# A change to a kernel

A Trainium2 kernel in raw Bass. Each change is traced through the code before it is run; then its result is given, and at the end why.

## The inputs

From the reference program:

~~~python
kernel_name = 'mk_xattn_ffn_d2_seqx_r4_ba8db4'
~~~

The reference program's inputs, by name, type and shape:

~~~text
x: float32 [4, 512, 512]
ctx_2048: float32 [4, 512, 512]
mask_Bx1xS2_ff0: float32 [4, 1, 512]
L0_ffn_Wsh_up: float32 [2, 512, 256]
L0_ffn_Wsh_down: float32 [2, 256, 512]
L0_ffn_Wrt_up: float32 [16, 512, 256]
L0_ffn_Wrt_down: float32 [16, 256, 512]
L0_ffn_W_router: float32 [512, 16]
L1_xattn_Wq: float32 [512, 2048]
L1_xattn_Wk: float32 [512, 2048]
L1_xattn_Wv: float32 [512, 2048]
L1_xattn_Wo: float32 [2048, 512]
L1_ffn_W1: float32 [2048, 512]
L1_ffn_W2: float32 [512, 2048]
L1_ffn_W3: float32 [2048, 512]
~~~

## The kernel

This version passes the check below. Parts that the changes do not touch are left out, as marked.

~~~python
from contextlib import ExitStack
import concourse.bass as bass
from concourse import mybir
F32 = mybir.dt.float32
F32R = mybir.dt.float32r
BF16 = mybir.dt.bfloat16
U32 = mybir.dt.uint32
I32 = mybir.dt.int32
ALU = mybir.AluOpType
ACT = mybir.ActivationFunctionType
AX = mybir.AxisListType
P = 128
B, S, D = 4, 512, 512
KD = D // P
TB = S // P
NT = B * TB
EPS = 1e-5
RSQRT_BITS = 0x5F375A86
FP8_MAX = 448.0
FP8_AMAX_EPS = 1e-12
FP8_MIN_NORMAL = 2.0 ** -6
ROUND_MAGIC = 1.5 * 2.0 ** 20
EXPONENT_BITS = 0x7F800000
E_SH, E_RT, DE = 2, 16, 256
E_ALL = E_SH + E_RT
KE = DE // P
K_TOP = 2
NSLOT = (K_TOP * B * S + E_RT * (P - 1)) // P
XG_RING, Y_RING, RAW_RING, STORE_LAG = 3, 3, 4, 6
H, HD = 16, 128
PAIRS = B // 2
FH = 2048
GH = 256
KG = GH // P
NG = FH // GH
W2_COLS = 64
W2_CHUNKS = D // W2_COLS
W2_EARLY = 2
def three_pass(pe, out, w_hi, w_lo, x_hi, x_lo, k_tiles):
    for k in range(k_tiles):
        for j, (w, x) in enumerate(((w_hi, x_hi), (w_hi, x_lo), (w_lo, x_hi))):
            ins = pe.matmul(out, w(k), x(k), start=(k == 0 and j == 0), stop=(k == k_tiles - 1 and j == 2))
    return ins
def f32(ap):
    return ap.bitcast(F32)
class Alloc:
    def __init__(self, nc, ctx, tag):
        self.nc, self.ctx, self.tag, self.sems = nc, ctx, tag, []
    def sb(self, name, shape, dt=F32):
        return self.ctx.enter_context(self.nc.sbuf_tensor(f"{self.tag}_{name}", [P] + shape, dt))
    def ps(self, name, shape, dt=F32):
        return self.ctx.enter_context(self.nc.psum_tensor(f"{self.tag}_{name}", [P] + shape, dt))
    def sem(self, name):
        self.sems.append(self.nc.alloc_semaphore(f"{self.tag}_{name}"))
        return self.sems[-1]
class RowStats:
    def __init__(self, nc, ctx, x_res):
        sb = lambda name, shape, dt=F32: ctx.enter_context(nc.sbuf_tensor(name, [P] + shape, dt))
        self.x_res = x_res
        self.raw = sb("row_stats", [NT, 6])
        self.mean_var = sb("mean_var", [NT, 2])
        self.rstd = sb("rstd", [NT])
        self.bits = sb("rstd_bits", [NT], U32)
        self.root = sb("rstd_root", [NT])
        self.work = sb("rstd_work", [NT])
        self.chain = ctx.enter_context(nc.semaphore("row_stats_chain"))
        self.links = 0
    def link(self, dve, ins):
        self.links += 1
        ins.then_inc(self.chain, 1)
        dve.wait_ge(self.chain, self.links)
    def read(self, dve, g):
        for j in range(TB * g, TB * (g + 1)):
            ins = dve.bn_stats(self.raw[:, j, :], self.x_res[:, j, :])
        self.link(dve, ins)
    def read_tile(self, dve, j, last):
        ins = dve.bn_stats(self.raw[:, j, :], self.x_res[:, j, :])
        if last:
            self.link(dve, ins)
    def finish(self, dve, g, n):
        link = lambda ins: self.link(dve, ins)
        tiles = slice(TB * g, TB * (g + n))
        bits, root, work = self.bits[:, tiles], self.root[:, tiles], self.work[:, tiles]
        for j in range(TB * g, TB * (g + n)):
            ins = dve.bn_aggr(self.mean_var[:, j, :], self.raw[:, j, :])
        link(ins)
        var = self.mean_var[:, tiles, 1]
        link(dve.tensor_scalar(var, var, EPS, None, ALU.add))
        link(dve.tensor_scalar(bits, var.bitcast(U32), 1, None, ALU.logical_shift_right))
        link(dve.tensor_scalar(root.bitcast(U32), bits, -1.0, float(RSQRT_BITS), ALU.mult, ALU.add))
        for step in range(4):
            out = self.rstd[:, tiles] if step == 3 else root
            link(dve.scalar_tensor_tensor(out=work, in0=root, scalar=-0.5, in1=root, op0=ALU.mult, op1=ALU.mult))
            link(dve.tensor_tensor(work, work, var, ALU.mult))
            link(dve.scalar_tensor_tensor(out=out, in0=work, scalar=1.5, in1=root, op0=ALU.add, op1=ALU.mult))
    def compute(self, dve, g, n=1):
        for batch in range(g, g + n):
            self.read(dve, batch)
        self.finish(dve, g, n)
class RawWeights:
    def __init__(self, nc, ctx, shapes, slices):
        self.slices = slices
        self.raw = {n: ctx.enter_context(nc.sbuf_tensor(f"w{n}_raw", [P] + shape, F32)) for n, shape in shapes.items()}
        self.loaded = {n: ctx.enter_context(nc.semaphore(f"w{n}_in")) for n in shapes}
    def load(self, sp, n, index):
        src = self.slices[n]
        sp.dma_start(self.raw[n][:], src[index] if isinstance(index, int) else src[bass.ds(index, 1)]
                     ).then_inc(self.loaded[n], 16)
class LayerNorm:
    def __init__(self, al, stats, ident, banks, later_banks=None, keep=False, other_banks=()):
        self.stats, self.ident, self.banks, self.later_banks = stats, ident, banks, later_banks or banks
        self.other_banks = dict(other_banks)
        self.keep = keep
        self.xn = al.sb("ln_xn", [NT if keep else TB, D])
        self.xn_ready = al.sem("ln_xn_ready")
        self.turned = al.sem("ln_turned")
        self.hi_ready = al.sem("ln_hi_ready")
        self.lo_ready = al.sem("ln_lo_ready")
    def bank(self, nth, j):
        banks = self.all_banks(nth)
        return banks[j % len(banks)]
    def all_banks(self, nth):
        return self.other_banks.get(nth) or (self.later_banks if nth else self.banks)
    def row(self, nth, j):
        return TB * nth + j if self.keep else j
    def vector_norm(self, dve, g, nth):
        if nth > 0 and not self.keep:
            dve.wait_ge(self.turned, TB * nth)
        for j in range(TB):
            i = TB * g + j
            dve.tensor_scalar(self.xn[:, self.row(nth, j), :], self.stats.x_res[:, i, :], self.stats.mean_var[:, i, 0:1],
                              self.stats.rstd[:, i:i + 1], ALU.subtract, ALU.mult).then_inc(self.xn_ready, 1)
    def tensor_turn(self, pe, nth, tiles=range(TB), bank_free=None, banks_free=None):
        if banks_free:
            banks_free()
        for j in tiles:
            n = TB * nth + j
            pe.wait_ge(self.xn_ready, n + 1)
            if bank_free:
                bank_free(j)
            size = len(self.all_banks(nth))
            if j >= size:
                pe.wait_ge(self.lo_ready, n - size + 1)
            for k in range(KD):
                ins = pe.transpose(self.bank(nth, j)[:, k * P:(k + 1) * P], self.xn[:, self.row(nth, j), k * P:(k + 1) * P],
                                   self.ident[:, :])
            ins.then_inc(self.turned, 1)
    def scalar_hi(self, act, nth, xT_hi, slot, tiles=range(TB)):
        for j in tiles:
            act.wait_ge(self.turned, TB * nth + j + 1)
            c = (TB * slot + j) * P
            act.activation(xT_hi[:, :, c:c + P], self.bank(nth, j)[:, :].rearrange("p (k t) -> p k t", k=KD),
                           ACT.Copy).then_inc(self.hi_ready, 1)
    def vector_lo(self, dve, nth, xT_hi, xT_lo, slot, tiles=range(TB)):
        for j in tiles:
            dve.wait_ge(self.hi_ready, TB * nth + j + 1)
            c = (TB * slot + j) * P
            dve.tensor_tensor(xT_lo[:, :, c:c + P], self.bank(nth, j)[:, :].rearrange("p (k t) -> p k t", k=KD),
                              f32(xT_hi[:, :, c:c + P]), ALU.subtract).then_inc(self.lo_ready, 1)
def batch_product_phase(nc, x, ctx_in, bias, consts, x_res, ident, stats):
    with ExitStack() as ctx:
        al = Alloc(nc, ctx, "a")
        raw = al.sb("ctx_raw", [NT, D])
        xn = al.sb("xn", [NT, D])
        scaled = al.sb("scaled", [2, TB, D])
        power = al.sb("power", [2, TB, D])
        lifted = al.sb("lifted", [2, TB, D])
        neg_mean = al.sb("neg_mean", [NT])
        cq = al.sb("cq", [2, TB, D], BF16)
        xqT = al.sb("xqT", [2, KD, S], BF16)
        bias_bc = al.sb("bias_bc", [B, D])
        lower_ident = al.sb("lower_ident", [P])
        amax_parts = al.sb("amax_parts", [2, B])
        amax = al.sb("amax", [2])
        amax_all = al.sb("amax_all", [2])
        inv_amax = al.sb("inv_amax", [2])
        scale = al.sb("scale", [2])
        unscale = al.sb("unscale", [2])
        banks = [al.ps(f"out{t}", [D]) for t in range(TB)]
        turn = [al.ps(f"turn{t}", [KD * P]) for t in range(TB)]
        x_in = [al.sem(f"x_in{g}") for g in range(B)]
        c_in = [al.sem(f"c_in{g}") for g in range(B)]
        const_in = al.sem("const_in")
        bias_in = al.sem("bias_in")
        const_ready = al.sem("const_ready")
        chain = al.sem("chain")
        neg_mean_ready = al.sem("neg_mean_ready")
        centred = al.sem("centred")
        xn_ready = al.sem("xn_ready")
        xn_last = al.sem("xn_last")
        biased = al.sem("biased")
        amax_ready = al.sem("amax_ready")
        amax_over = al.sem("amax_over")
        scale_ready = al.sem("scale_ready")
        scaled_ready = al.sem("scaled_ready")
        lifted_ready = al.sem("lifted_ready")
        c_ready = al.sem("c_ready")
        x_ready = al.sem("x_ready")
        turned = al.sem("turned")
        turned_out = al.sem("turned_out")
        product = al.sem("product")
        added = al.sem("added")
        block = ctx.enter_context(nc.Block())
        tiles = lambda a, g: a[g].rearrange("(t p) d -> p t d", p=P)
        BIAS_ORDER = [B - 1, *range(B - 1)]
        @block.sync
        def _(sp):
            for g in range(B):
                sp.dma_start(x_res[:, TB * g:TB * g + TB, :], tiles(x, g)).then_inc(x_in[g], 16)
            for g in range(B):
                sp.dma_start(raw[:, TB * g:TB * g + TB, :], tiles(ctx_in, g)).then_inc(c_in[g], 16)
            sp.dma_start(ident[:, :], consts[0]).then_inc(const_in, 16)
            for b in range(B):
                sp.dma_start(bias_bc[:, b, :], bias[b].partition_broadcast(P)).then_inc(bias_in, 16)
        @block.gpsimd
        def _(pool):
            pool.wait_ge(bias_in, 16 * B)
            for b in BIAS_ORDER:
                pool.wait_ge(*((xn_ready, b + 1) if b + 1 < B else (xn_last, 1)))
                for t in range(TB):
                    x_tile = x_res[:, TB * b + t, :]
                    ins = pool.tensor_tensor(x_tile, x_tile, bias_bc[:, b, :], ALU.add)
                ins.then_inc(biased, 1)
            pool.wait_ge(amax_ready, 1)
            nc.gpsimd.partition_all_reduce(amax_all[:, :], amax[:, :], P,
                                           bass.bass_isa.ReduceOp.max).then_inc(amax_over, 1)
        @block.scalar
        def _(act):
            act.wait_ge(neg_mean_ready, 1)
            for g in range(B - 1):
                batch = range(TB * g, TB * g + TB)
                for i in batch:
                    ins = act.activation(xn[:, i, :], x_res[:, i, :], ACT.Identity, bias=neg_mean[:, i:i + 1])
                ins.then_inc(centred, 1)
                act.wait_ge(centred, g + 1)
                for i in batch:
                    ins = act.activation(xn[:, i, :], xn[:, i, :], ACT.Copy, scale=stats.rstd[:, i:i + 1])
                ins.then_inc(xn_ready, 1)
            act.wait_ge(const_in, 16)
            act.activation(lower_ident[:, :], ident[:, :], ACT.Copy, scale=-ROUND_MAGIC).then_inc(const_ready, 1)
            act.wait_ge(scale_ready, 1)
            def scale_group(n, src, which):
                if n >= 2:
                    act.wait_ge(lifted_ready, n - 1)
                act.activation(scaled[:, n % 2], src, ACT.Copy,
                               scale=scale[:, which:which + 1]).then_inc(scaled_ready, 1)
            scale_group(0, xn[:, 0:TB, :], 0)
            scale_group(1, raw[:, 0:TB, :], 1)
            for b in range(B):
                if b + 1 < B:
                    scale_group(2 * b + 2, xn[:, TB * b + TB:TB * b + 2 * TB, :], 0)
                    scale_group(2 * b + 3, raw[:, TB * b + TB:TB * b + 2 * TB, :], 1)
                if b > 1:
                    act.wait_ge(product, TB * (b - 1))
                for t in range(TB):
                    act.wait_ge(turned, TB * b + t + 1)
                    act.activation(xqT[:, b % 2, :, t * P:(t + 1) * P], turn[t].rearrange("p (k t) -> p k t", k=KD),
                                   ACT.Copy).then_inc(turned_out, 1)
        @block.vector
        def _(dve):
            links = [0]
            def link(ins):
                links[0] += 1
                ins.then_inc(chain, 1)
                dve.wait_ge(chain, links[0])
            def batch_amax(which, values, g):
                return dve.tensor_reduce(amax_parts[:, which, g:g + 1], values[:, TB * g:TB * g + TB, :], AX.XY,
                                         ALU.max, apply_absolute_value=True)
            for g in range(B):
                dve.wait_ge(x_in[g], 16)
                stats.read(dve, g)
            stats.finish(dve, 0, B)
            dve.tensor_scalar(neg_mean[:, :], stats.mean_var[:, :, 0], -1.0, None, ALU.mult).then_inc(neg_mean_ready, 1)
            for i in range(TB * (B - 1), TB * B):
                ins = dve.tensor_scalar(xn[:, i, :], x_res[:, i, :], stats.mean_var[:, i, 0:1],
                                        stats.rstd[:, i:i + 1], ALU.subtract, ALU.mult)
            ins.then_inc(xn_last, 1)
            for g in range(B):
                dve.wait_ge(c_in[g], 16)
                batch_amax(1, raw, g)
            dve.wait_ge(xn_last, 1)
            batch_amax(0, xn, B - 1)
            for g in range(B - 1):
                dve.wait_ge(xn_ready, g + 1)
                ins = batch_amax(0, xn, g)
            link(ins)
            dve.tensor_reduce(amax[:, :], amax_parts[:, :, :], AX.X, ALU.max).then_inc(amax_ready, 1)
            dve.wait_ge(amax_over, 1)
            link(dve.tensor_scalar(amax[:, :], amax_all[:, :], FP8_AMAX_EPS, None, ALU.max))
            link(dve.reciprocal(inv_amax[:, :], amax[:, :]))
            dve.tensor_scalar(scale[:, :], inv_amax[:, :], FP8_MAX, None, ALU.mult).then_inc(scale_ready, 1)
            dve.wait_ge(scale_ready, 1)
            link(dve.tensor_tensor(unscale[:, 0:1], scale[:, 0:1], scale[:, 1:2], ALU.mult))
            link(dve.reciprocal(unscale[:, 1:2], unscale[:, 0:1]))
            def lift(n):
                y, m = scaled[:, n % 2], power[:, n % 2]
                dve.wait_ge(scaled_ready, n + 1)
                if n >= 2 and n % 2 == 0:
                    dve.wait_ge(turned, TB * (n // 2))
                link(dve.tensor_scalar(m.bitcast(U32), y.bitcast(U32), EXPONENT_BITS, None, ALU.bitwise_and))
                link(dve.tensor_scalar(m, m, FP8_MIN_NORMAL, None, ALU.max))
                dve.scalar_tensor_tensor(out=lifted[:, n % 2], in0=m, scalar=ROUND_MAGIC, in1=y, op0=ALU.mult,
                                         op1=ALU.add).then_inc(lifted_ready, 1)
            def lower_c(b):
                q = cq[:, b % 2]
                dve.wait_ge(lifted_ready, 2 * b + 2)
                if b > 1:
                    dve.wait_ge(product, TB * (b - 1))
                link(dve.scalar_tensor_tensor(out=q, in0=power[:, 1], scalar=-ROUND_MAGIC, in1=lifted[:, 1], op0=ALU.mult,
                                              op1=ALU.add))
                dve.tensor_scalar(q, q, FP8_MAX, -FP8_MAX, ALU.min, ALU.max).then_inc(c_ready, 1)
            def clip_x(b):
                q = xqT[:, b % 2]
                dve.wait_ge(turned_out, TB * (b + 1))
                dve.tensor_scalar(q, q, FP8_MAX, -FP8_MAX, ALU.min, ALU.max).then_inc(x_ready, 1)
            def add(b):
                dve.wait_ge(biased, BIAS_ORDER.index(b) + 1)
                for t in range(TB):
                    i = TB * b + t
                    dve.wait_ge(product, i + 1)
                    dve.scalar_tensor_tensor(out=x_res[:, i, :], in0=banks[t][:, :], scalar=unscale[:, 1:2],
                                             in1=x_res[:, i, :], op0=ALU.mult, op1=ALU.add).then_inc(added, 1)
            for b in range(B):
                lift(2 * b)
                lift(2 * b + 1)
                lower_c(b)
                clip_x(b)
                if b > 0:
                    add(b - 1)
                    dve.wait_ge(added, TB * b)
                    stats.read(dve, b - 1)
            stats.finish(dve, 0, B - 1)
            add(B - 1)
            dve.wait_ge(added, NT)
            stats.read(dve, B - 1)
        @block.tensor
        def _(pe):
            pe.wait_ge(const_ready, 1)
            for b in range(B):
                pe.wait_ge(lifted_ready, 2 * b + 1)
                for t in range(TB):
                    if b > 0:
                        pe.wait_ge(turned_out, TB * (b - 1) + t + 1)
                    for k in range(KD):
                        ks = slice(k * P, (k + 1) * P)
                        pe.matmul(turn[t][:, ks], lifted[:, 0, t, ks], ident[:, :], start=True, stop=False)
                        ins = pe.matmul(turn[t][:, ks], power[:, 0, t, ks], lower_ident[:, :], start=False, stop=True)
                    ins.then_inc(turned, 1)
                pe.wait_ge(c_ready, b + 1)
                pe.wait_ge(x_ready, b + 1)
                for t in range(TB):
                    if b > 0:
                        pe.wait_ge(added, TB * (b - 1) + t + 1)
                    for k in range(KD):
                        ins = pe.matmul(banks[t][:, :], xqT[:, b % 2, k, t * P:(t + 1) * P], cq[:, b % 2, k, :],
                                        start=(k == 0), stop=(k == KD - 1))
                    ins.then_inc(product, 1)
    return al.sems
def experts_phase(nc, Wsh_up, Wsh_down, Wrt_up, Wrt_down, W_router, W2, W2_scratch, x_res, ident, stats, head_weights,
                  y_dram, gate, slot, retired):
    xg_dram = nc.dram_tensor("tokens_by_expert", (NSLOT * P, D), F32, kind="Internal").ap()
    with ExitStack() as ctx:
        al = Alloc(nc, ctx, "e")
        up_raw = al.sb("up_raw", [2, KD, DE])
        up_hi = al.sb("up_hi", [2, KD, DE], F32R)
        up_lo = al.sb("up_lo", [2, KD, DE], F32R)
        down_raw = al.sb("down_raw", [2, KE, D])
        down_hi = al.sb("down_hi", [2, KE, D], F32R)
        down_lo = al.sb("down_lo", [2, KE, D], F32R)
        router_raw = al.sb("router_raw", [KD, E_RT])
        zeros = al.sb("zeros", [KD])
        w2a = al.sb("w2a", [FH // P, W2_COLS])
        w2b = al.sb("w2b", [FH // P, W2_COLS])
        probs = al.sb("probs", [NT, E_RT])
        rest = al.sb("rest", [NT, E_RT])
        first = al.sb("first", [NT, E_RT])
        score = al.sb("score", [NT, E_RT])
        rank = al.sb("rank", [NT, E_RT])
        place = al.sb("place", [NT, E_RT])
        chosen = al.sb("chosen", [NT + 1, E_RT], BF16)
        below = al.sb("below", [P], BF16)
        ones = al.sb("ones", [P], BF16)
        top = al.sb("top", [NT])
        inv = al.sb("inv", [NT])
        slot_f = al.sb("slot_f", [NT])
        tiles_u = al.sb("tiles_u", [E_RT], U32)
        tiles_f = al.sb("tiles_f", [E_RT])
        run = [al.sb(f"run{i}", [8 + E_RT]) for i in range(2)]
        begin = al.sb("begin", [E_RT])
        tile_no = al.sb("tile_no", [NSLOT])
        passed = al.sb("passed", [NSLOT, E_RT])
        tile_f = al.sb("tile_f", [NSLOT])
        tile_expert = al.sb("tile_expert", [NSLOT], I32)
        xn = al.sb("xn", [NT, D])
        xg = al.sb("xg", [XG_RING, D])
        bank = [al.ps(f"bank{i}", [S]) for i in range(8)]
        up_bank = [[bank[0], bank[1]], [bank[2], bank[3]]]
        down_bank = bank[4:7]
        aux = bank[7]
        turn_bank = bank[0:7]
        logits_bank = aux[:, 0:NT * E_RT].rearrange("p (t e) -> p t e", e=E_RT)
        place_bank = aux[:, 0:(NT + 1) * E_RT].rearrange("p (t e) -> p t e", e=E_RT)
        xgT_bank, mid_bank = bank[0:2], bank[2:4]
        midT_bank, y_bank = [bank[7], bank[6]], bank[4:6]
        routing = ExitStack()
        places = Alloc(nc, routing, "e").sb("x32", [6, KD, S])
        x32 = [places[:, i] for i in (4, 5, 3, 1)]
        routing.close()
        dense = ExitStack()
        ald = Alloc(nc, dense, "e")
        xT_hi = ald.sb("xT_hi", [2, KD, S], F32R)
        xT_lo = ald.sb("xT_lo", [2, KD, S], F32R)
        mid_hi = ald.sb("mid_hi", [2, KE, S], F32R)
        mid_lo = ald.sb("mid_lo", [2, KE, S], F32R)
        dense.close()
        up_raws = [up_raw[:, 0], up_raw[:, 1], *(al.sb(f"up_raw{i}", [KD, DE])[:, :, :] for i in (2, 3))]
        down_raws = [down_raw[:, 0], down_raw[:, 1], *(al.sb(f"down_raw{i}", [KE, D])[:, :, :] for i in (2, 3))]
        xgT_hi, xgT_lo = al.sb("xgT_hi", [2, KD, P], F32R), al.sb("xgT_lo", [2, KD, P], F32R)
        gmid = al.sb("gmid", [2, DE])
        midT_hi, midT_lo = al.sb("midT_hi", [2, KE, P], F32R), al.sb("midT_lo", [2, KE, P], F32R)
        y_out = al.sb("y_out", [Y_RING, D])
        up_in = [al.sem(f"up_in{i}") for i in range(RAW_RING)]
        down_in = [al.sem(f"down_in{i}") for i in range(RAW_RING)]
        router_in = al.sem("router_in")
        xn_ready = al.sem("xn_ready")
        x32_turned, x32_ready = al.sem("x32_turned"), al.sem("x32_ready")
        xT_hi_ready, xT_ready = al.sem("xT_hi_ready"), al.sem("xT_ready")
        again_turned = al.sem("again_turned")
        again_hi_ready, again_ready = al.sem("again_hi_ready"), al.sem("again_ready")
        up_hi_ready = al.sem("up_hi_ready")
        up_ready = al.sem("up_ready")
        down_hi_ready = al.sem("down_hi_ready")
        down_ready = al.sem("down_ready")
        routed = al.sem("routed")
        w2_in = al.sem("w2_in")
        w2_step = al.sem("w2_step")
        w2_out = al.sem("w2_out")
        exp_ready = al.sem("exp_ready")
        gate_chain = al.sem("gate_chain")
        shifted = al.sem("shifted")
        const_ready = al.sem("const_ready")
        zeros_ready = al.sem("zeros_ready")
        cleared = al.sem("cleared")
        chosen_ready = al.sem("chosen_ready")
        placed = al.sem("placed")
        slots_ready = al.sem("slots_ready")
        map_ready = al.sem("map_ready")
        scattered = al.sem("scattered")
        up_done = al.sem("up_done")
        gelu_ready = al.sem("gelu_ready")
        mid_hi_ready = al.sem("mid_hi_ready")
        mid_ready = al.sem("mid_ready")
        down_done = al.sem("down_done")
        added = al.sem("added")
        xg_in = [al.sem(f"xg_in{i}") for i in range(XG_RING)]
        xg_turned = al.sem("xg_turned")
        xgT_hi_ready, xgT_ready = al.sem("xgT_hi_ready"), al.sem("xgT_ready")
        g_up_done = al.sem("g_up_done")
        gmid_ready = al.sem("gmid_ready")
        gmid_turned = al.sem("gmid_turned")
        midT_hi_ready, midT_ready = al.sem("midT_hi_ready"), al.sem("midT_ready")
        g_down_done = al.sem("g_down_done")
        y_ready = al.sem("y_ready")
        y_stored = [al.sem(f"y_stored{i}") for i in range(Y_RING)]
        block = ctx.enter_context(nc.Block())
        rows = lambda a: a.rearrange("(k p) n -> p k n", p=P)
        UNITS = B * E_SH
        turned_over = lambda t: t[:, :].rearrange("p (k t) -> p k t", t=P)
        @block.sync
        def _(sp):
            sp.dma_start(router_raw[:, :, :], rows(W_router)).then_inc(router_in, 16)
            for i in range(E_SH):
                sp.dma_start(up_raw[:, i], rows(Wsh_up[i])).then_inc(up_in[i], 16)
                sp.dma_start(down_raw[:, i], rows(Wsh_down[i])).then_inc(down_in[i], 16)
            sp.wait_ge(zeros_ready, 2)
            sp.dma_start(xg_dram.rearrange("(t p) d -> p t d", p=P),
                         xg[:, 0:1, :].to_broadcast([P, NSLOT, D])).then_inc(cleared, 16)
            up_flat = Wrt_up.rearrange("e (k p) m -> e p k m", p=P)
            down_flat = Wrt_down.rearrange("e (k p) m -> e p k m", p=P)
            def load(i):
                r = i % RAW_RING
                expert = sp.value_load(tile_expert[0:1, i:i + 1], min_val=0, max_val=E_RT - 1)
                if i < E_SH:
                    sp.wait_ge(up_ready, i + 1)
                elif i < RAW_RING:
                    sp.wait_ge(up_done, UNITS * KE)
                else:
                    sp.wait_ge(up_ready, E_SH + i - RAW_RING + 1)
                sp.dma_start(up_raws[r], up_flat[bass.ds(expert, 1)]).then_inc(up_in[r], 16)
                if i < E_SH:
                    sp.wait_ge(down_ready, i + 1)
                elif i >= RAW_RING:
                    sp.wait_ge(down_ready, E_SH + i - RAW_RING + 1)
                sp.dma_start(down_raws[r], down_flat[bass.ds(expert, 1)]).then_inc(down_in[r], 16)
                if i >= XG_RING:
                    sp.wait_ge(xg_turned, i - XG_RING + 1)
                if i == 0:
                    sp.wait_ge(scattered, 16 * 2 * NT)
                sp.dma_start(xg[:, i % XG_RING, :], xg_dram[i * P:(i + 1) * P, :]).then_inc(xg_in[i % XG_RING], 16)
            def store(i):
                sp.wait_ge(y_ready, i + 1)
                sp.dma_start(y_dram[i * P:(i + 1) * P, :], y_out[:, i % Y_RING, :]).then_inc(y_stored[i % Y_RING], 16)
            sp.wait_ge(map_ready, 1)
            for i in range(NSLOT):
                load(i)
                if i >= STORE_LAG:
                    store(i - STORE_LAG)
            for i in range(NSLOT - STORE_LAG, NSLOT):
                store(i)
            sp.wait_ge(w2_out, 16 * W2_CHUNKS)
            for i in range(Y_RING):
                sp.wait_ge(y_stored[i], 16 * len(range(i, NSLOT, Y_RING)))
        @block.gpsimd
        def _(pool):
            nc.clear_and_free_semaphores(retired)
            pool.memset(zeros[:, :], 0.0).then_inc(zeros_ready, 1)
            pool.memset(xg[:, 0, :], 0.0).then_inc(zeros_ready, 1)
            pool.wait_ge(zeros_ready, 1)
            for e in range(E_RT):
                pool.memset(rank[:, :, e:e + 1], float(E_RT - e)).then_inc(const_ready, 1)
            pool.memset(ones[:, :], 1.0).then_inc(const_ready, 1)
            pool.memset(chosen[:, NT, :], 0.0).then_inc(const_ready, 1)
            for i in range(2):
                pool.memset(run[i][:, 0:8], 0.0).then_inc(const_ready, 1)
            pool.iota(tile_no[:, :], [[1, NSLOT]], base=0, channel_multiplier=0,
                      allow_small_or_imprecise_dtypes=True).then_inc(const_ready, 1)
            pool.wait_ge(const_ready, E_RT + 5)
            pool.affine_select(below[:, :], ones[:, :], [[1, P]], ALU.is_gt, 0.0, base=0,
                               channel_multiplier=-1).then_inc(const_ready, 1)
            def butterfly_load(c):
                if c > 0:
                    pool.wait_ge(w2_out, 16 * c)
                pool.dma_start(w2a[:, :, :], W2[c]).then_inc(w2_in, 16)
            def butterfly(c, s):
                src, dst = (w2a, w2b) if s % 2 == 0 else (w2b, w2a)
                halves = lambda a, h: a.rearrange("p (n h s) d -> p n h (s d)", h=2, s=1 << s)[:, :, h, :]
                if s > 0:
                    pool.wait_ge(w2_step, 8 * c + 2 * s)
                else:
                    pool.wait_ge(w2_in, 16 * (c + 1))
                pool.tensor_tensor(halves(dst, 0), halves(src, 0), halves(src, 1), ALU.add).then_inc(w2_step, 1)
                pool.tensor_tensor(halves(dst, 1), halves(src, 0), halves(src, 1), ALU.subtract).then_inc(w2_step, 1)
            def butterfly_store(c):
                pool.wait_ge(w2_step, 8 * (c + 1))
                pool.dma_start(W2_scratch[:, :, c * W2_COLS:(c + 1) * W2_COLS], w2a[:, :, :]).then_inc(w2_out, 16)
            butterfly_load(0)
            for name in "qkvo":
                head_weights.load(pool, name, 0)
            pool.wait_ge(cleared, 16)
            for i in range(2):
                pool.wait_ge(slots_ready, i + 1)
                for j in range(NT):
                    pool.indirect_dma_start(
                        xg_dram[:, :], bass.IndirectOffsetOnAxis(ap=slot[i][:, j:j + 1], axis=0), xn[:, j, :], None,
                        bounds_check=NSLOT * P - 1, oob_is_err=False).then_inc(scattered, 16)
            for c in range(W2_EARLY):
                for s in range(4):
                    butterfly(c, s)
                butterfly_store(c)
                butterfly_load(c + 1)
            W2_TILES = 7
            for n in range(W2_TILES * (W2_CHUNKS - W2_EARLY) - 1):
                pool.wait_ge(y_ready, n + 1)
                c, step = W2_EARLY + n // W2_TILES, n % W2_TILES
                if 0 < step < 5:
                    butterfly(c, step - 1)
                elif step == 5:
                    butterfly_store(c)
                elif step == 6:
                    butterfly_load(c + 1)
# ... lines 571 to 598 left out
            def shared_up_hi(i):
                act.wait_ge(up_in[i], 16)
                act.activation(up_hi[:, i], up_raw[:, i], ACT.Copy).then_inc(up_hi_ready, 1)
            def shared_down_hi(i):
                act.wait_ge(down_in[i], 16)
                act.activation(down_hi[:, i], down_raw[:, i], ACT.Copy).then_inc(down_hi_ready, 1)
# ... lines 605 to 683 left out
        def _(dve):
            links = [0]
            def link(ins):
                links[0] += 1
                ins.then_inc(gate_chain, 1)
                dve.wait_ge(gate_chain, links[0])
# ... lines 690 to 696 left out
            def add(s):
                for t in range(TB):
                    n = s * TB + t
                    dve.wait_ge(down_done, n + 1)
                    x_tile = x_res[:, TB * (s // 2) + t, :]
                    dve.tensor_tensor(x_tile, down_bank[n % 3][:, :], x_tile, ALU.add).then_inc(added, 1)
            def softmax_head():
                dve.wait_ge(routed, NT)
# ... lines 705 to 747 left out
            def norm(b):
                for i in range(TB * b, TB * (b + 1)):
                    dve.tensor_scalar(xn[:, i, :], x_res[:, i, :], stats.mean_var[:, i, 0:1], stats.rstd[:, i:i + 1],
                                      ALU.subtract, ALU.mult).then_inc(xn_ready, 1)
            def lo(b):
                dve.wait_ge(xT_hi_ready, b + 1)
                dve.tensor_tensor(xT_lo[:, b], x32[b], f32(xT_hi[:, b]), ALU.subtract).then_inc(xT_ready, 1)
# ... lines 755 to 760 left out
            def shared_up_lo(i):
                dve.wait_ge(up_hi_ready, i + 1)
                dve.tensor_tensor(up_lo[:, i], up_raw[:, i], f32(up_hi[:, i]), ALU.subtract).then_inc(up_ready, 1)
            def shared_down_lo(i):
                dve.wait_ge(down_hi_ready, i + 1)
                dve.tensor_tensor(down_lo[:, i], down_raw[:, i], f32(down_hi[:, i]), ALU.subtract).then_inc(down_ready, 1)
# ... lines 767 to 973 left out
def attention_phase(nc, ctxT, moved, x_res, ident, stats, head_weights, y_dram, gates, slots, retired):
    with ExitStack() as ctx:
        al = Alloc(nc, ctx, "t")
        W = PAIRS * S
        Q4 = 4
        BLK = P // Q4
        GROUPS = H // 2
# ... lines 981 to 1002 left out
        sem = al.sem
# ... lines 1004 to 1025 left out
        block = ctx.enter_context(nc.Block())
        flat = lambda a: a.rearrange("p a b c -> p (a b c)") if len(a.shape) == 4 else a.rearrange("p a b -> p (a b)")
        tiles = lambda a: a.rearrange("p (t d) -> p t d", d=D)
        y_first = [[tiles(blocks[:, :, :, :, :].rearrange("p a b c d -> p (a b c d)")), tiles(flat(pT_raw[:, :, :, :]))],
                   [tiles(flat(f32(pT_hi[:, :, :, :]))), tiles(flat(f32(pT_lo[:, :, :, :])))]]
        y_later = [tiles(flat(c_raw[:, :, :, :])), ln.xn]
        UNITS = H * 2
        LAST = PAIRS * UNITS - 1
        SCALE = float(HD) ** -0.5
        known = lambda n: isinstance(n, int)
        def run_groups(engine, group, apart=1):
# ... lines 1037 to 1044 left out
        def _(sp):
            def ctx_load(r, c):
                if r > 0 or c >= 2:
                    sp.wait_ge(c_ready, 4 * r + c - 1)
                i, half = c // 2, c % 2
                src = ctxT[2 * r + i].rearrange("(k p) s -> p k s", p=P)
                sp.dma_start(c_raw[:, c % 2], src[:, 2 * half:2 * half + 2, :]).then_inc(c_in[c % 2], 16)
            def move(n, p):
                for q in range(Q4):
                    if q == 0:
                        sp.wait_ge(p_movable, n + 1)
                    elif not (known(n) and n == 0):
                        sp.wait_ge(p_ready, (n - 1) * Q4 + (q + 1))
                    sp.dma_start(moved[p % 2, q].rearrange("a i n -> i a n"),
                                 blocks[q * BLK:(q + 1) * BLK].rearrange("p a t u j -> p a (t u j)")).then_inc(p_out[q], 16)
                for q in range(Q4):
                    sp.wait_ge(p_out[q], 16 * (n + 1))
                    sp.dma_start(pT_raw[:, q].rearrange("p t n -> p (t n)"),
                                 moved[p % 2, q].rearrange("a i n -> (a i) n")).then_inc(p_moved[q], 16)
            def group(r, g):
                for p in range(4):
                    if known(g) and g == GROUPS - 1 and p in (1, 3):
                        for c in (p - 1, p):
                            ctx_load(1, c)
                    move(4 * g + p, p)
            for c in range(4):
                ctx_load(0, c)
            run_groups(sp, group)
        @block.gpsimd
        def _(pool):
# ... lines 1075 to 1078 left out
            def refill(r, n, i):
                index = following(i, r, GROUPS if n == "v" else H)
                if index is not None:
                    head_weights.load(pool, n, index)
            def split(r, n, i, done, count, after=None):
                zero = zeros[:, 0:1 if n == "o" else KD].unsqueeze(2).to_broadcast([P] + sizes[n])
# ... lines 1085 to 1173 left out
            def query(n):
                act.wait_ge(q_done, n + 1)
                act.activation(q_hi[:, :], q_bank[:, :], ACT.Copy, scale=SCALE).then_inc(q_hi_ready, 1)
            def key(n):
                act.wait_ge(k_done, n + 1)
                act.activation(k_hi[:, :], score_bank[0][:, :], ACT.Copy).then_inc(k_hi_ready, 1)
# ... lines 1180 to 1188 left out
            def turned(n, q):
                act.wait_ge(p_moved[q], 16 * (n + 1))
                act.activation(pT_hi[:, q], pT_raw[:, q], ACT.Copy).then_inc(p_hi_ready, 1)
# ... lines 1192 to 1217 left out
            def group(r, g):
                for p in range(4):
                    unit(r, g, p)
# ... lines 1221 to 1238 left out
        def _(dve):
# ... lines 1240 to 1243 left out
            def project_k(n):
                dve.wait_ge(k_hi_ready, n + 1)
                dve.tensor_tensor(k_lo[:, :], score_bank[0][:, :], f32(k_hi[:, :]), ALU.subtract).then_inc(k_ready, 1)
# ... lines 1247 to 1255 left out
            def add(r, n, p, t):
                dve.wait_ge(out_done, n * TB + (t + 1))
                x_tile = x_res[:, TB * (2 * r + p % 2) + t, :]
                dve.scalar_tensor_tensor(out=x_tile, in0=out_bank[t % 2][:, :], scalar=inv[:, p, t:t + 1], in1=x_tile,
                                         op0=ALU.mult, op1=ALU.add).then_inc(added, 1)
            def turn(n, t):
# ... lines 1262 to 1335 left out
            def combine_tile(b, t):
                j = TB * b + t
                dve.wait_ge(y_tile[b][t], 32)
                for i in range(2):
                    dve.scalar_tensor_tensor(out=x_res[:, j, :], in0=y_first[b][i][:, t, :], scalar=gates[i][:, j:j + 1],
                                             in1=x_res[:, j, :], op0=ALU.mult, op1=ALU.add).then_inc(combined, 1)
                    dve.wait_ge(combined, 2 * j + i + 1)
                stats.read_tile(dve, j, t == TB - 1)
            def combine(b, i, outputs):
# ... lines 1345 to 1347 left out
                for t in range(TB):
                    j = TB * b + t
                    dve.scalar_tensor_tensor(out=x_res[:, j, :], in0=outputs[i][:, t, :], scalar=gates[i][:, j:j + 1],
                                             in1=x_res[:, j, :], op0=ALU.mult, op1=ALU.add).then_inc(combined, 1)
            for n in "qkv":
                dve.wait_ge(w_hi_ready[n], 1)
# ... lines 1354 to 1463 left out
            def group(r, g):
                for p in range(4):
                    unit(r, g, p)
# ... lines 1467 to 1477 left out
def hadamard_ffn_phase(nc, x_res, ident, had_in, stats, group_weights, out):
    with ExitStack() as ctx:
        al = Alloc(nc, ctx, "f")
# ... lines 1481 to 1495 left out
        sem = al.sem
# ... lines 1497 to 1511 left out
        FWHT_SCALE = float(FH) ** -0.5
        @block.sync
        def _(sp):
            for name in "132":
                group_weights.load(sp, name, 0)
            sp.dma_start(had_raw[:, :], had_in).then_inc(had_loaded, 16)
            with sp.Fori(1, NG) as g:
                for kind, name in enumerate("13"):
                    sp.wait_ge(up_ready, (g - 1) * 2 + kind + 1)
                    group_weights.load(sp, name, g)
                sp.wait_ge(w2_ready, g)
                group_weights.load(sp, "2", g)
            for b in range(B):
                sp.wait_ge(added, (NG - 1) * B * TB + (b + 1) * TB)
                sp.dma_start(out[b].rearrange("(t p) d -> p t d", p=P), x_res[:, TB * b:TB * b + TB, :]
                             ).then_inc(stored, 16)
            sp.wait_ge(stored, 16 * B)
        @block.gpsimd
        def _(pool):
            zero = zeros[:, :].unsqueeze(2)
            def split(g, i, first):
                for kind, (name, done) in enumerate((("1", gate_done), ("3", lin_done))):
                    pool.wait_ge(group_weights.loaded[name], (g + 1) * 16)
                    if not first:
                        pool.wait_ge(done, (g - 1) * (B * KG))
                    pool.tensor_tensor(up_hi[i][kind][:], raw[name][:], zero.to_broadcast([P, KD, GH]),
                                       ALU.add).then_inc(up_hi_ready, 1)
                    pool.wait_ge(up_hi_ready, 2 * g + (kind + 1))
                    pool.tensor_tensor(up_lo[i][kind][:], raw[name][:], f32(up_hi[i][kind][:]),
                                       ALU.subtract).then_inc(up_ready, 1)
                pool.wait_ge(group_weights.loaded["2"], (g + 1) * 16)
                if not (isinstance(g, int) and g == 0):
                    pool.wait_ge(had_done, g * KG)
                pool.tensor_tensor(w2T_hi[:], raw["2"][:], zero[:, 0:KG].to_broadcast([P, KG, D]),
                                   ALU.add).then_inc(w2_hi_ready, 1)
                pool.wait_ge(w2_hi_ready, g + 1)
                pool.tensor_tensor(w2T_lo[:], raw["2"][:], f32(w2T_hi[:]), ALU.subtract).then_inc(w2_ready, 1)
            pool.memset(zeros[:, :], 0.0).then_inc(zeros_ready, 1)
            pool.wait_ge(zeros_ready, 1)
            split(0, 0, True)
            split(1, 1, True)
            with pool.Fori(1, NG // 2) as n:
                split(2 * n, 0, False)
                split(2 * n + 1, 1, False)
        @block.scalar
        def _(act):
            def had_hi(g, i, k):
                act.wait_ge(had_done, g * KG + (k + 1))
                act.activation(down_hi[:, i, k, :], down_bank[k][:, :], ACT.Copy,
                               scale=FWHT_SCALE).then_inc(down_hi_ready, 1)
            def unit(u, b, between=None):
                for k in range(KG):
                    act.wait_ge(gate_done, u * KG + (k + 1))
                    if not (isinstance(u, int) and u == 0):
                        act.wait_ge(mid_done, (u - 1) * KG + (k + 1))
                    act.activation(silu[:, k, :], gate_bank[k][:, :], ACT.Silu).then_inc(silu_ready, 1)
                if between:
                    between()
                for k in range(KG):
                    act.wait_ge(mid_done, u * KG + (k + 1))
                    act.activation(mid_hi[:, b % 2, k, :], lin_bank[k][:, :], ACT.Copy).then_inc(mid_hi_ready, 1)
            def group(g, i, last, start=False):
                for b in range(B):
                    if not (last and b == B - 1):
                        unit(g * B + (b + 1), b + 1)
                    if start and b + 2 < B:
                        ln.scalar_hi(act, b + 2, xT_hi, b + 2)
                    if not last and b < KG:
                        had_hi(g + 1, 1 - i, b)
            ln.scalar_hi(act, 0, xT_hi, 0)
            act.wait_ge(had_loaded, 16)
            act.activation(had[:, :], had_raw[:, :], ACT.Copy).then_inc(had_ready, 1)
            unit(0, 0, lambda: ln.scalar_hi(act, 1, xT_hi, 1))
            for k in range(KG):
                had_hi(0, 0, k)
            group(0, 0, False, True)
            group(1, 1, False)
            with act.Fori(1, NG // 2 - 1) as n:
                group(2 * n, 0, False)
                group(2 * n + 1, 1, False)
            group(NG - 2, 0, False)
            group(NG - 1, 1, True)
        @block.vector
        def _(dve):
            def had_lo(g, i, k):
                dve.wait_ge(down_hi_ready, g * KG + (k + 1))
                dve.scalar_tensor_tensor(out=down_lo[:, i, k, :], in0=down_bank[k][:, :], scalar=FWHT_SCALE,
                                         in1=f32(down_hi[:, i, k, :]), op0=ALU.mult,
                                         op1=ALU.subtract).then_inc(down_ready, 1)
            def unit(u, b, between=None):
                for k in range(KG):
                    dve.wait_ge(silu_ready, u * KG + (k + 1))
                    dve.wait_ge(lin_done, u * KG + (k + 1))
                    dve.tensor_tensor(lin_bank[k][:, :], lin_bank[k][:, :], silu[:, k, :],
                                      ALU.mult).then_inc(mid_done, 1)
                if between:
                    between()
                for k in range(KG):
                    dve.wait_ge(mid_hi_ready, u * KG + (k + 1))
                    dve.tensor_tensor(mid_lo[:, b % 2, k, :], lin_bank[k][:, :], f32(mid_hi[:, b % 2, k, :]),
                                      ALU.subtract).then_inc(mid_ready, 1)
            def group(g, i, last, start=False):
                for b in range(B):
                    if start and b == 0:
                        stats.compute(dve, 2, 2)
                    if start and b + 2 < B:
                        ln.vector_norm(dve, b + 2, b + 2)
                    if not (last and b == B - 1):
                        unit(g * B + (b + 1), b + 1)
                    for t in range(TB):
                        dve.wait_ge(down_done, g * (B * TB) + (b * TB + t + 1))
                        x_tile = x_res[:, TB * b + t, :]
                        dve.tensor_tensor(x_tile, down_bank[t][:, :], x_tile, ALU.add).then_inc(added, 1)
                    if start and b + 2 < B:
                        ln.vector_lo(dve, b + 2, xT_hi, xT_lo, b + 2)
                    if not last and b < KG:
                        had_lo(g + 1, 1 - i, b)
            ln.vector_norm(dve, 0, 0)
            ln.vector_lo(dve, 0, xT_hi, xT_lo, 0)
            ln.vector_norm(dve, 1, 1)
            unit(0, 0, lambda: ln.vector_lo(dve, 1, xT_hi, xT_lo, 1))
            for k in range(KG):
                had_lo(0, 0, k)
            group(0, 0, False, True)
            group(1, 1, False)
            with dve.Fori(1, NG // 2 - 1) as n:
                group(2 * n, 0, False)
                group(2 * n + 1, 1, False)
            group(NG - 2, 0, False)
            group(NG - 1, 1, True)
        @block.tensor
        def _(pe):
            def hadamard(g, k, unit_before):
                if unit_before is not None:
                    pe.wait_ge(added, unit_before * TB + (k + 1))
                pe.wait_ge(w2_ready, g + 1)
                pe.matmul(down_bank[k][:, :], had[:, :], w2T_hi[:, k, :], start=True, stop=False)
                pe.matmul(down_bank[k][:, :], had[:, :], w2T_lo[:, k, :], start=False, stop=True).then_inc(had_done, 1)
            def up(u, g, i, b):
                cols = slice(b * S, (b + 1) * S)
                for k in range(KG):
                    ks = slice(k * P, (k + 1) * P)
                    if not (isinstance(u, int) and u == 0):
                        pe.wait_ge(mid_ready, (u - 1) * KG + (k + 1))
                    for kind, bank, done in ((0, gate_bank[k], gate_done), (1, lin_bank[k], lin_done)):
                        if b == 0 and k == 0:
                            pe.wait_ge(up_ready, 2 * g + (kind + 1))
                        three_pass(pe, bank[:, :], lambda c: up_hi[i][kind][:, c, ks],
                                   lambda c: up_lo[i][kind][:, c, ks], lambda c: xT_hi[:, c, cols],
                                   lambda c: xT_lo[:, c, cols], KD).then_inc(done, 1)
            def group(g, i, start, last):
                for b in range(B):
                    u = g * B + b
                    if start and b + 1 < B:
                        pe.wait_ge(ln.lo_ready, TB * (b + 2))
                    if b + 1 < B:
                        up(u + 1, g, i, b + 1)
                    elif not last:
                        up(u + 1, g + 1, 1 - i, 0)
                    if b == 0:
                        pe.wait_ge(down_ready, (g + 1) * KG)
                    pe.wait_ge(mid_ready, (u + 1) * KG)
                    for t in range(TB):
                        if t + 1 == b and t < KG and not last:
                            pe.wait_ge(down_ready, (g + 1) * KG + (t + 1))
                        if not (start and b == 0):
                            pe.wait_ge(added, (u - 1) * TB + (t + 1))
                        ts = slice(t * P, (t + 1) * P)
                        three_pass(pe, down_bank[t][:, :], lambda k: mid_hi[:, b % 2, k, ts],
                                   lambda k: mid_lo[:, b % 2, k, ts], lambda k: down_hi[:, i, k, :],
                                   lambda k: down_lo[:, i, k, :], KG).then_inc(down_done, 1)
                    if start and b + 2 < B:
                        ln.tensor_turn(pe, b + 2, bank_free=lambda j: pe.wait_ge(added, u * TB + (KG + j % KG + 1)))
                    if not last and b < KG:
                        hadamard(g + 1, b, u)
            ln.tensor_turn(pe, 0)
            pe.wait_ge(ln.lo_ready, TB)
            up(0, 0, 0, 0)
            ln.tensor_turn(pe, 1)
            pe.wait_ge(had_ready, 1)
            for k in range(KG):
                hadamard(0, k, None)
            group(0, 0, True, False)
            group(1, 1, False, False)
            with pe.Fori(1, NG // 2 - 1) as n:
                group(2 * n, 0, False, False)
                group(2 * n + 1, 1, False, False)
            group(NG - 2, 0, False, False)
            group(NG - 1, 1, False, True)
def build(nc, x, ctx_in, ctxT, bias, Wsh_up, Wsh_down, Wrt_up, Wrt_down, W_router, Wq, Wk, Wv, Wo, W1, W2, W3, consts, out):
    W2_scratch = nc.dram_tensor("W2_outer_hadamard", (P, FH // P, D), F32, kind="Internal").ap()
    y_dram = nc.dram_tensor("outputs_by_expert", (NSLOT * P, D), F32, kind="Internal").ap()
    moved = nc.dram_tensor("turned_blocks", (2, 4, 4, P // 4, TB * P), F32, kind="Internal").ap()
    with ExitStack() as ctx:
        x_res = ctx.enter_context(nc.sbuf_tensor("x_res", [P, NT, D], F32))
        ident = ctx.enter_context(nc.sbuf_tensor("ident", [P, P], F32))
        gates = [ctx.enter_context(nc.sbuf_tensor(f"gate{i}", [P, NT], F32)) for i in range(2)]
        slots = [ctx.enter_context(nc.sbuf_tensor(f"slot{i}", [P, NT], U32)) for i in range(2)]
        stats = RowStats(nc, ctx, x_res)
        head_slices = {"q": Wq, "k": Wk, "v": Wv, "o": Wo.rearrange("(h p) (k n) -> h p k n", p=P, k=1)}
        head_weights = RawWeights(nc, ctx, {"q": [KD, HD], "k": [KD, HD], "v": [KD, 2 * HD], "o": [1, D]}, head_slices)
        retired = batch_product_phase(nc, x, ctx_in, bias, consts, x_res, ident, stats)
        retired = experts_phase(nc, Wsh_up, Wsh_down, Wrt_up, Wrt_down, W_router, W2, W2_scratch, x_res, ident, stats,
                                head_weights, y_dram, gates, slots, retired)
        attention_phase(nc, ctxT, moved, x_res, ident, stats, head_weights, y_dram, gates, slots, retired)
        group_slices = {"1": W1, "3": W3, "2": W2_scratch.rearrange("p (g k) d -> g p k d", k=KG)}
        group_weights = RawWeights(nc, ctx, {"1": [KD, GH], "3": [KD, GH], "2": [KG, D]}, group_slices)
        hadamard_ffn_phase(nc, x_res, ident, consts[1], stats, group_weights, out)
_INS = ["x", "ctx_2048", "ctxT", "mask_Bx1xS2_ff0", "L0_ffn_Wsh_up", "L0_ffn_Wsh_down", "L0_ffn_Wrt_up", "L0_ffn_Wrt_down",
        "L0_ffn_W_router", "L1_xattn_Wq", "L1_xattn_Wk", "L1_xattn_Wv", "L1_xattn_Wo", "L1_ffn_W1", "L1_ffn_W2",
        "L1_ffn_W3"]
def kernel(**inputs):
# ... lines 1724 to 1740 left out
    for name, a in [(n, inputs[n]) for n in _INS] + [("consts", consts)]:
        a = np.ascontiguousarray(a)
        arrays[f"in_{name}_dram"] = a
        args.append(nc.dram_tensor(f"in_{name}_dram", a.shape, mb.dt.from_np(a.dtype), kind="ExternalInput").ap())
    out = nc.dram_tensor("out_0_dram", (4, 512, 512), mb.dt.float32, kind="ExternalOutput").ap()
# ... lines 1746 to 1749 left out
~~~

## The check

Each version is built for the chip and then run in the instruction-level simulator with its race detector on. The run must end, and the outputs must be finite and agree with the reference within bounds. A version can fail by a data race, a semaphore race, a deadlock, NaN or inf, wrong values, a read of memory that it has not written, or a refusal by the build. The simulator fills memory that was never written with NaN and refuses most reads of bytes that still belong to an earlier tile. The race detector takes semaphore waits and drains, with what follows from them, as order. Queue order serves between TensorE's matmuls and transposes, except in the row-tile case below; on another engine it does not order a compute instruction's write after an earlier compute instruction's read, whatever the distance. It also counts as data races, when nothing orders them, two engines on one PSUM bank and 32-partition quadrant, reads included; two matmuls from different row tiles of one tiling mode into one bank and quadrant; and two Pool instructions in which different Q7 cores both read or both write the same 16 partitions, the cores being counted from each operand's start partition. A wait on an engine's compute instruction covers its earlier compute instructions. Most reads of SBUF or PSUM bytes last written under another tensor's name are refused, padding included.

## Change 1, to the kernel above

~~~diff
--- before.py
+++ after.py
@@ -188,7 +188,7 @@
         centred = al.sem("centred")
         xn_ready = al.sem("xn_ready")
         xn_last = al.sem("xn_last")
-        biased = al.sem("biased")
+        biased, biased_here = al.sem("biased"), al.sem("biased_here")
         amax_ready = al.sem("amax_ready")
         amax_over = al.sem("amax_over")
         scale_ready = al.sem("scale_ready")
@@ -202,7 +202,7 @@
         added = al.sem("added")
         block = ctx.enter_context(nc.Block())
         tiles = lambda a, g: a[g].rearrange("(t p) d -> p t d", p=P)
-        BIAS_ORDER = [B - 1, *range(B - 1)]
+        POOL_BIAS, VECTOR_BIAS = (B - 1, 0), (1, 2)
         @block.sync
         def _(sp):
             for g in range(B):
@@ -215,7 +215,7 @@
         @block.gpsimd
         def _(pool):
             pool.wait_ge(bias_in, 16 * B)
-            for b in BIAS_ORDER:
+            for b in POOL_BIAS:
                 pool.wait_ge(*((xn_ready, b + 1) if b + 1 < B else (xn_last, 1)))
                 for t in range(TB):
                     x_tile = x_res[:, TB * b + t, :]
@@ -266,6 +266,12 @@
             def batch_amax(which, values, g):
                 return dve.tensor_reduce(amax_parts[:, which, g:g + 1], values[:, TB * g:TB * g + TB, :], AX.XY,
                                          ALU.max, apply_absolute_value=True)
+            def add_bias(b):
+                dve.wait_ge(bias_in, 16 * B)
+                for t in range(TB):
+                    x_tile = x_res[:, TB * b + t, :]
+                    ins = dve.tensor_tensor(x_tile, x_tile, bias_bc[:, b, :], ALU.add)
+                ins.then_inc(biased_here, 1)
             for g in range(B):
                 dve.wait_ge(x_in[g], 16)
                 stats.read(dve, g)
@@ -285,6 +291,7 @@
                 ins = batch_amax(0, xn, g)
             link(ins)
             dve.tensor_reduce(amax[:, :], amax_parts[:, :, :], AX.X, ALU.max).then_inc(amax_ready, 1)
+            add_bias(VECTOR_BIAS[0])
             dve.wait_ge(amax_over, 1)
             link(dve.tensor_scalar(amax[:, :], amax_all[:, :], FP8_AMAX_EPS, None, ALU.max))
             link(dve.reciprocal(inv_amax[:, :], amax[:, :]))
@@ -292,6 +299,8 @@
             dve.wait_ge(scale_ready, 1)
             link(dve.tensor_tensor(unscale[:, 0:1], scale[:, 0:1], scale[:, 1:2], ALU.mult))
             link(dve.reciprocal(unscale[:, 1:2], unscale[:, 0:1]))
+            add_bias(VECTOR_BIAS[1])
+            dve.wait_ge(biased_here, 2)
             def lift(n):
                 y, m = scaled[:, n % 2], power[:, n % 2]
                 dve.wait_ge(scaled_ready, n + 1)
@@ -314,7 +323,7 @@
                 dve.wait_ge(turned_out, TB * (b + 1))
                 dve.tensor_scalar(q, q, FP8_MAX, -FP8_MAX, ALU.min, ALU.max).then_inc(x_ready, 1)
             def add(b):
-                dve.wait_ge(biased, BIAS_ORDER.index(b) + 1)
+                dve.wait_ge(biased, len(POOL_BIAS))
                 for t in range(TB):
                     i = TB * b + t
                     dve.wait_ge(product, i + 1)
~~~

### Trace

1. The hunks in order.
 - Semaphores: `biased_here` is allocated through `al.sem` beside `biased`.
 - Constants: `BIAS_ORDER = [3, 0, 1, 2]` becomes `POOL_BIAS = (3, 0)` and `VECTOR_BIAS = (1, 2)`.
 - Pool loop: it covers `POOL_BIAS`, touching `x_res` tiles 12..15 and 0..3.
 - Vector: new `add_bias(b)` reads `bias_bc[:, b, :]`, updates `x_res` tiles 4b..4b+3 in place and increments `biased_here`.
 - Vector: `add_bias(1)` comes after the `amax` reduction and before the `amax_over` wait.
 - Vector: `add_bias(2)` follows the `unscale` reciprocal, then `dve.wait_ge(biased_here, 2)`.
 - `add(b)`: its wait becomes `biased >= len(POOL_BIAS)`, which is 2.

2. Coverage of batches. Pool handles b=3 (tiles 12..15) and b=0 (tiles 0..3). Vector handles b=1 (tiles 4..7) and b=2 (tiles 8..11). Every batch gets the bias exactly once. All of `batch_product_phase` is printed, and no use of `BIAS_ORDER` remains: the Pool loop and `add` were its only users.

3. Pool loop by hand. At b=3, `b + 1 < B` is false, so the wait is `xn_last >= 1`. That is incremented by the last of the Vector `tensor_scalar` instructions over i=12..15, which read `x_res`. At b=0 the wait is `xn_ready >= 1`, incremented by the scalar engine's second pass over xn tiles 0..3. Before that pass, `act.wait_ge(centred, 1)` covers the reads of `x_res` tiles 0..3. Each Pool batch ends with `biased` +1, so the final value is 2. The Vector `bn_stats` reads of all batches were waited for through `stats.chain` before `xn_last` or `neg_mean_ready` could rise.

4. Can `add_bias(1)` overwrite `x_res` tiles 4..7 while the scalar engine still reads them? The loop `for g in range(B - 1): dve.wait_ge(xn_ready, g + 1)` ends with `xn_ready >= 3`. The scalar engine reaches 2 only after `centred >= 2`, which follows its reads of tiles 4..7, and 3 only after its reads of tiles 8..11. Both Vector calls stand after this wait, so the scalar reads are finished. Its later groups use `xn` and `raw`, never `x_res`.

5. What of Vector's own earlier accesses to those tiles, where queue order counts for nothing? `stats.read` reads tiles 4..7 and 8..11 with `bn_stats` and calls `self.link`, whose `wait_ge(self.chain, ...)` covers the four instructions. The Vector normalisation reads only tiles 12..15. The DMA writes of tiles 4..11 were taken in by `dve.wait_ge(x_in[g], 16)` for g=1 and 2. Nothing of Vector's own is open against the in-place writes.

6. `bias_bc` as a source for Vector. Sync writes it with four DMAs, each +16 on `bias_in`. `add_bias` waits for `bias_in >= 64`, the full count of all four, so no partial count can pass it, in keeping with the Trainium skill's DMA page, which says only the full increment means the data has landed. Pool waits for the same 64. Two engines reading one SBUF buffer is not a conflict. Sync has no wait before these DMAs, so the new wait cannot block for ever.

7. Legality of the new instruction. `x_tile` and `bias_bc[:, b, :]` are both [128, 512] fp32 in SBUF from partition 0, with the output likewise. The Trainium skill's Vector page describes a hang for two SBUF inputs that start in different quadrants; here both start in quadrant 0. The output coincides exactly with the first input, and `tensor_tensor` has no 2-port mode, so the split-half overlap hazard does not arise. The port shared with Pool costs time only.

8. Do the four instructions in one `add_bias` conflict? For b=1 they write tiles 4, 5, 6 and 7, disjoint 2 KiB rows. Only the last carries the increment, and a wait on an engine's compute instruction covers its earlier compute instructions. After `add_bias(1)` the neighbours are `tensor_scalar(amax, amax_all)` and the reciprocal into `inv_amax`, separate buffers. The order between the `amax` reduction and its overwriting still comes from `amax_ready`, then `amax_over`. `add_bias(2)` follows a linked reciprocal and touches neither `scale` nor `unscale`.

9. `biased_here` counts: 1 after batch 1, 2 after batch 2. The single wait asks for 2, the total, so both increments are needed and no other engine increments it. The later `add(1)` and `add(2)` read and write tiles 4..11 after that wait. Their read-after-write and write-after-write against `add_bias` are therefore closed.

10. Is the new `add` wait adequate? For b=0, previously 2 was required, and 2 now includes Pool's batch 0. For b=3, 2 includes batch 3, which was first. For b=1 and 2 the bias is Vector's own, closed by step 9, and the Pool wait is merely surplus. Since 2 is the final value, it is reachable whenever Pool finishes batches 3 and 0.

11. Cycle check. Pool needs `xn_last`, `xn_ready >= 1`, then `amax_ready`. Vector increments `amax_ready` before `add_bias(1)`, so Pool's `partition_all_reduce` is not behind the new work. Vector then needs `amax_over`, given by Pool with no dependence on `biased_here`. `scale_ready` is raised before `add_bias(2)`, so the scalar engine goes on to scale groups 0 and 1 meanwhile. Its group 2 waits on `lifted_ready >= 1`, which Vector supplies after its `biased_here` wait. No loop closes.

12. Did the shortened Pool loop remove an order someone relied on? Pool formerly waited for `xn_ready >= 3` before the reduction. It now gets there through `amax_ready`, after Vector's own wait for 3. The reduction reads `amax`, written just before that increment, and writes `amax_all`, which is first read after `amax_over`. That holds without the removed waits.

13. Values and retirement. Stats and `xn` are taken from unbiased `x_res`, as before. Each element is still one fp32 addition of x and bias, followed by the product. `add(b)` then `stats.read` sees biased data through `added`. `biased_here` joins `al.sems`, so it enters the retired list with `biased`. One extra semaphore is small growth, and no SBUF is added.

14. Weighing. Nothing met so far fails. The riskiest new access is Vector's in-place write of `x_res` tiles 4..11, against the scalar engine's centring reads. It is closed by `dve.wait_ge(xn_ready, g + 1)` reaching 3, with `dve.wait_ge(biased_here, 2)` closing the later updates. The left-out lines lie in other phases and do not decide this. The forecast is that the version passes.

Verdict before the run: it passes the check (chance of passing: 96 in 100).

### Result

The version passed the check. It also gave the right result on a Trainium2 chip.

## Why change 1 passed

A near version failed with a data race:

~~~text
RaceCondition: Single-core race (core 0)
READ(a_bias_bc) without proper synchronization with prior op WRITE(a_bias_bc) that updates a_bias_in to 32, but this READ only waited on a_bias_in >= 0. The prior op is SDMA packets on HWDGE queue of SP (qSPDynamicHW) engines 0,1,2,3,4,5,6,7,8,9,10,11,12,13,14,15 (#10 on engine 0).
Prior Instruction I-62 :  SP DMACopy out=[dt.float32@a_bias_bc_set+512:[[2048, 128], [1, 512]]] in=[dt.float32@in_mask_Bx1xS2_ff0_dram_set+512:[[0, 128], [1, 512]]] queue=qSPDynamicHW mode=Copy oob_is_err=True cce_op=AluOpType.bypass single_packet=False ant_dge_precooked=True  update:S[a_bias_in]+=16
[cut]
~~~

From that version to this one:

~~~diff
--- before.py
+++ after.py
@@ -268,4 +268,5 @@
                                          ALU.max, apply_absolute_value=True)
             def add_bias(b):
+                dve.wait_ge(bias_in, 16 * B)
                 for t in range(TB):
                     x_tile = x_res[:, TB * b + t, :]
~~~

The new Vector call `add_bias(VECTOR_BIAS[0])` reads `bias_bc[:, 1, :]`, which Sync fills by DMA. Before the change only Pool read that buffer in this phase, behind `pool.wait_ge(bias_in, 16 * B)`. Vector's waits up to that call concern `x_in`, `c_in`, `xn_last`, `xn_ready` and its own chains, and none of them implies that the bias has arrived. `dve.wait_ge(bias_in, 16 * B)` inside `add_bias` supplies the order: four DMAs of +16 make 64, the full total.

The near version lacks exactly this line. Its message names a read of `a_bias_bc` that "only waited on a_bias_in >= 0", against a DMA writing from element 512, the b=1 row, which takes the semaphore to 32. The reader is likely the first `tensor_tensor` of `add_bias(1)`; the message does not print it. `add_bias(2)` stands after `amax_over`, which Pool raises only after its own `bias_in` wait, so that call was ordered even without the line.

The other new access, writing `x_res` tiles 4 to 11 in place, is held by `dve.wait_ge(xn_ready, g + 1)` reaching 3, after the scalar engine's centring reads. The rule rests on the message and on the Trainium skill's DMA page: a reader must wait for the full completion count, directly or through a semaphore that implies it.

The trace in hindsight. The forecast was right. Step 6 decided it, naming the `bias_in >= 64` wait in `add_bias`; step 4 closed the in-place writes of tiles 4 to 11. Step 14 ranked the `x_res` write as riskiest, while the near run shows that the `bias_bc` read was the exposed one. The result settles the cycle question of step 11 and the counts of 2 in steps 9 and 10 for the simulator, and the chip run gave the right result too. No step rested on left-out lines, since this phase is printed whole.

To carry over. When work moves from one engine to another, list every input the old engine had waited for, DMA-filled constants included, and check that the new engine waits for the full count, directly or through a semaphore that implies it, before its first read.
